# A change to a kernel

A Trainium2 kernel in Tile for eight cores. Each change is traced through the code before it is run; then its result is given, and at the end why.

## The inputs

From the reference program:

~~~python
kernel_name = 'mk_sandwich_d2_jaxref_r8_ad774d'
~~~

The reference program's inputs, by name, type and shape, before any split over the cores:

~~~text
L0_attn_hidden_states: bfloat16 [8, 256, 256]
L0_attn_w_qkv: bfloat16 [256, 768]
L0_attn_b_qkv: bfloat16 [768]
L0_attn_w_proj: bfloat16 [256, 256]
L0_attn_b_proj: bfloat16 [256]
L0_ffn_router_w: bfloat16 [256, 64]
L0_ffn_router_bias: bfloat16 [64]
L0_ffn_wg: bfloat16 [64, 256, 64]
L0_ffn_wu: bfloat16 [64, 256, 64]
L0_ffn_wd: bfloat16 [64, 64, 256]
L0_ffn_swg: bfloat16 [2, 256, 256]
L0_ffn_swu: bfloat16 [2, 256, 256]
L0_ffn_swd: bfloat16 [2, 256, 256]
L1_attn_W_in: bfloat16 [9248, 256]
L1_attn_conv_w: bfloat16 [512, 1, 4]
L1_attn_conv_b: bfloat16 [512]
L1_attn_A_log: bfloat16 [32]
L1_attn_D_param: bfloat16 [512]
L1_attn_dt_bias: bfloat16 [32]
L1_attn_W_out: bfloat16 [256, 512]
L1_ffn_W0: bfloat16 [1024, 256]
L1_ffn_bias0: bfloat16 [1024]
L1_ffn_W1: bfloat16 [256, 1024]
L1_ffn_bias1: bfloat16 [256]
~~~

## The kernel

This version passes the check below. Lines that stand in the diff are not repeated here, as marked.

~~~python
import math
import numpy as np
import ml_dtypes
from concourse import mybir
import concourse.bass as bass
BF = mybir.dt.bfloat16
F32 = mybir.dt.float32
ACTF = mybir.ActivationFunctionType
ALU = mybir.AluOpType
AX = mybir.AxisListType
def input_shard_spec():
    return {"L0_attn_hidden_states": (("core_a", "core_b", "hbm"), None, None)}
def _consts():
    bf = ml_dtypes.bfloat16
# ... lines 15 to 47 stand in the diff
        return bass.AP(tensor=ap1d.tensor, offset=ap1d.offset, ap=[[0, 128], [1, n]])
    from contextlib import ExitStack
    with ExitStack() as es:
        wp = es.enter_context(tc.tile_pool(name="wp", bufs=1))
# ... lines 52 to 90 stand in the diff
        nc.sync.dma_start(out=swu[:], in_=ins["L0_ffn_swu"].rearrange("s (p k) f -> p s k f", k=2))
        swd = wp.tile([128, 4, 256], BF, name="swd")
        nc.sync.dma_start(out=swd[:], in_=ins["L0_ffn_swd"].rearrange("s (m p) d -> p (s m) d", p=128))
# ... lines 94 to 110 stand in the diff
        cw = wp.tile([128, 512, 4], BF, name="cw", tag="ev", bufs=2)
# ... lines 112 to 121 stand in the diff
        wvT = wp.tile([128, 2, 512], BF, name="wvT")
        nc.sync.dma_start_transpose(out=wvT[:], in_=Win[0:512, :])
        wgtT = wp.tile([128, 2, 512], BF, name="wgtT")
        nc.sync.dma_start_transpose(out=wgtT[:], in_=Win[512:1024, :])
        wdtT = wp.tile([128, 2, 32], BF, name="wdtT")
        nc.sync.dma_start_transpose(out=wdtT[:], in_=Win[9216:9248, :])
        wBT, wCT = [], []
        for c in range(4):
            a = wp.tile([128, 2, 1024], BF, name=f"wBT{c}")
            nc.sync.dma_start_transpose(out=a[:], in_=Win[1024 + 1024 * c:2048 + 1024 * c, :])
            b = wp.tile([128, 2, 1024], BF, name=f"wCT{c}")
# ... lines 133 to 168 stand in the diff
            rs = sm.tile([128, 1], F32, name="rs", tag="rs", bufs=4)
            G.tensor_tensor(rs[:], ve[:], mhalf[:], op=ALU.pow)
            return rs
        def stats(src):
            st = sm.tile([128, 6], F32, name="st", tag="st", bufs=4)
            V.bn_stats(out=st[:], in_=src)
            mv = sm.tile([128, 2], F32, name="mv", tag="mv", bufs=4)
            V.bn_aggr(out=mv[:], in_=st[:])
            return mv, rstd(mv)
        def norm(src, dst):
            mv, rs = stats(src)
            V.tensor_scalar(dst, src, mv[:, 0:1], rs[:], op0=ALU.subtract, op1=ALU.mult)
        def post(y, xold, name):
            mv, rs = stats(y)
            tmp = sp.tile([128, 256], F32, name="lnt", tag="lnt")
            V.tensor_scalar(tmp[:], y, mv[:, 0:1], rs[:], op0=ALU.subtract, op1=ALU.mult)
# ... lines 185 to 192 stand in the diff
            o = ps[:, 0:128 * n].rearrange("p (k n) -> p k n", k=n)
            if eng is A:
                A.copy(dst, o)
            else:
# ... lines 197 to 211 stand in the diff
                        PE.matmul(o, w[:, k, 4 * m:4 * m + 4, :], xT[:, k, :], start=(k == 0), stop=False)
# ... lines 213 to 219 stand in the diff
            A.copy(va[:, t, :, 0:16], ps[:, 0:256].rearrange("p (h d) -> p h d", h=16))
            yield
            mx = []
            for kt in range(t + 1):
                K = slice(128 * kt, 128 * kt + 128)
                nm = sm.tile([128, 4, 4], F32, name="nm", tag="nm")
                bks = [wk() for _ in range(4)]
                if kt == t:
                    for i in range(4):
                        PE.matmul(v4(bks[i]), ident, mask.rearrange("p (o n) -> p o n", o=1).broadcast_to([128, 4, 128]), start=True, stop=True)
                for m in range(4):
                    for i in range(4):
                        R = slice(32 * i, 32 * i + 32)
                        PE.matmul(bks[i][:, 128 * m:128 * m + 128], qT[R, m, T], kT[R, m, K], start=(kt != t), stop=True, skip_group_check=True)
                for i in range(4):
# ... lines 235 to 248 stand in the diff
            V.tensor_tensor(q2[:], qT[:, :, T], ps[:, 0:512].rearrange("p (a b) -> p a b", a=4), op=ALU.add)
            yield
            av = acc()
            PE.matmul(av[:, 0:272], ident, zer[:], start=True, stop=True, skip_group_check=True)
            for kt in range(t + 1):
                K = slice(128 * kt, 128 * kt + 128)
                bks = [wk() for _ in range(4)]
                if kt == t:
                    for i in range(4):
                        PE.matmul(v4(bks[i]), mask, ident.rearrange("p (o n) -> p o n", o=1).broadcast_to([128, 4, 128]), start=True, stop=True)
                for m in range(4):
                    for i in range(4):
                        R = slice(32 * i, 32 * i + 32)
                        PE.matmul(bks[i][:, 128 * m:128 * m + 128], kT[R, m, K], q2[R, m, :], start=(kt != t), stop=True, skip_group_check=True)
                for i in range(4):
                    p = rot.tile([128, 4, 128], BF, name="P", tag="P", bufs=7)
                    A.activation(p[:], v4(bks[i]), ACTF.Exp)
                    for m in range(4):
                        h = 4 * m + i
                        PE.matmul(av[:, 17 * h:17 * h + 17], p[:, m, :], va[:, kt, h, :], start=False, stop=True, skip_group_check=True)
                yield
            av3 = av[:, 0:272].rearrange("p (h d) -> p h d", h=16)
            ri = sm.tile([128, 16], F32, name="ri", tag="ri")
            V.reciprocal(ri[:], av3[:, :, 16])
# ... lines 273 to 281 stand in the diff
            X1[t] = post(y[:, 0:256], xb[t][:], "x1")
            yield
        def moe(t):
            x1 = X1[t]
            xn = sp.tile([128, 256], BF, name="xn2", tag="xn", bufs=3)
# ... lines 287 to 295 stand in the diff
            V.tensor_tensor(sel[:], lg[:, 0:64], rbias[:], op=ALU.add)
            m8 = sm.tile([128, 8], F32, name="m8", tag="m8")
            V.max(m8[:], sel[:])
            nmx = sm.tile([128, 1], F32, name="nmx", tag="nmx")
            V.tensor_reduce(nmx[:], lg[:, 0:64], axis=AX.X, op=ALU.max, negate=True)
            ee = sm.tile([128, 64], F32, name="ee", tag="ee")
            A.activation(ee[:], lg[:, 0:64], ACTF.Exp, bias=nmx[:])
            em = sm.tile([128, 64], F32, name="em", tag="em")
            ssum = sm.tile([128, 1], F32, name="ssum", tag="ssum")
# ... lines 305 to 355 stand in the diff
        mst = {}
        def mamba(t):
            x2 = X2[t]
# ... lines 359 to 368 stand in the diff
            PE.matmul(vps[:], onesrow, bB[:, 0:512], start=False, stop=True)
# ... lines 370 to 385 stand in the diff
            A.activation(e1[:], ab[:], ACTF.Exp, scale=-1.0)
            l1 = sm.tile([128, 32], F32, name="l1", tag="l1")
            A.activation(l1[:], e1[:], ACTF.Ln, bias=1.0)
            dt = sm.tile([128, 32], F32, name="dt", tag="dt")
            V.scalar_tensor_tensor(dt[:], dps[:, 0:32], 0.0, l1[:], op0=ALU.max, op1=ALU.add)
# ... lines 391 to 397 stand in the diff
            V.tensor_copy(cum[:], cps[:, 0:32])
            c3 = sp.tile([128, 128], BF, name="c3", tag="c3")
            G.memset(c3[:, 96:128], 0.0)
            V.tensor_copy(c3[:, 0:32], cum[:])
            r1 = sm.tile([128, 32], F32, name="r1", tag="r1")
            V.tensor_tensor(r1[:], cum[:], c3[:, 0:32], op=ALU.subtract)
# ... lines 404 to 410 stand in the diff
                vs = wp.tile([128, 512], BF, name="vs")
                V.tensor_tensor(vs[:].rearrange("p (h d) -> p h d", h=32), val[:].rearrange("p (h d) -> p h d", h=32), es0[:].rearrange("p (h o) -> p h o", o=1).broadcast_to([128, 32, 16]), op=ALU.mult)
                mst["vs"] = vs
            else:
                ec = sm.tile([128, 32], F32, name="ec", tag="ec")
                A.activation(ec[:], cum[:], ACTF.Exp)
            dv = sp.tile([128, 512], BF, name="dv", tag="w1k", bufs=4)
            G.tensor_tensor(dv[:], val[:], Dbc[:], op=ALU.mult)
            yield
            Y = acc()
            PE.matmul(Y[:], ident, dv[:], start=True, stop=True, skip_group_check=True)
# ... lines 422 to 468 stand in the diff
                V.tensor_tensor(yg[:], Y[:], gate[:], op=ALU.mult)
            else:
                y1 = sp.tile([128, 512], F32, name="y1", tag="y1", bufs=1)
                V.tensor_tensor(y1[:].rearrange("p (h d) -> p h d", h=32), Yo[:].rearrange("p (h d) -> p h d", h=32), ec[:].rearrange("p (h o) -> p h o", o=1).broadcast_to([128, 32, 16]), op=ALU.mult)
                y2 = sp.tile([128, 512], F32, name="y2", tag="y2", bufs=1)
# ... lines 474 to 482 stand in the diff
            yield
        every = [wp.tile([128, 8, 256], BF, name=f"every{t}", tag="ev", bufs=2) for t in range(2)]
        mine = wp.tile([128, 2, 256], BF, name="mine")
        def ffn(t):
            x3 = X3[t]
# ... lines 488 to 498 stand in the diff
                    for k in range(2):
                        PE.matmul(o, w0T[k][:, 128 * n:128 * n + 128], xT[:, k, :], start=(k == 0), stop=False)
                    PE.matmul(o, bB[:, 544 + 128 * n:544 + 128 * n + 128], onesrow, start=False, stop=True)
                hh = rot.tile([128, 4, 128], BF, name="hT", tag="P", bufs=7)
# ... lines 503 to 509 stand in the diff
            mv, rs = stats(y[:, 0:256])
            tmp = sp.tile([128, 256], F32, name="lnt", tag="lnt")
            V.tensor_scalar(tmp[:], y[:, 0:256], mv[:, 0:1], rs[:], op0=ALU.subtract, op1=ALU.mult)
            V.tensor_tensor(mine[:, t, :], tmp[:], x3[:], op=ALU.add)
            yield
        X1, X2, X3 = {}, {}, {}
        def run(g, n=1000):
# ... lines 517 to 556 stand in the diff
                cc.remote_dma_broadcast_einops(every[t][:], mine[:, t], remote_sem=s, repeat="R p f -> S p R f")
            for t, s in ((0, s0), (1, s1)):
                cc.wait_inc(s, 16, acquire=[every[t][:]])
        for t in range(2):
            nc.sync.dma_start(out=out[:, 128 * t:128 * t + 128, :].rearrange("r p f -> p r f"), in_=every[t][:])
~~~

## The check

Each version is built for the chip and then run in the instruction-level simulator with its race detector on. The run must end, and the outputs must be finite and agree with the reference within bounds. A version can fail by a data race, a semaphore race, a deadlock, NaN or inf, wrong values, a read of memory that it has not written, or a refusal by the build. The simulator fills memory that was never written with NaN and refuses most reads of bytes that still belong to an earlier tile. Tile gives a tile its slot at its first write; tiles of one tag take their slots in the order in which the code first writes them, while other ready work may be reordered; a deadlock over slots is found when the kernel is built. The race detector takes semaphore waits and drains, with what follows from them, as order. Queue order serves between TensorE's matmuls and transposes, except in the row-tile case below; on another engine it does not order a compute instruction's write after an earlier compute instruction's read, whatever the distance. It also counts as data races, when nothing orders them, two engines on one PSUM bank and 32-partition quadrant, reads included; two matmuls from different row tiles of one tiling mode into one bank and quadrant; and two Pool instructions in which different Q7 cores both read or both write the same 16 partitions, the cores being counted from each operand's start partition. A wait on an engine's compute instruction covers its earlier compute instructions. Most reads of SBUF or PSUM bytes last written under another tensor's name are refused, padding included.

## Change 1, to the kernel above

~~~diff
--- before.py
+++ after.py
@@ -15,33 +15,33 @@
     ident = np.eye(128, dtype=np.float32)
     q = np.arange(128)
     mask = np.where(q[None, :] <= q[:, None], 0.0, -1.0e30).astype(np.float32)
-    posrow = np.zeros((128, 256), np.float32)
-    posrow[0] = 1.0
-    posrow[1] = np.arange(256)
+    rows = np.zeros((2, 1280), np.float32)
+    rows[0, 0:256] = 1.0
+    rows[1, 0:256] = np.arange(256)
     slopes = np.float32([2.0 ** (-0.5 * (i + 1)) for i in range(16)])
-    browq = np.zeros((128, 512), np.float32)
-    browk = np.zeros((128, 512), np.float32)
     for h in range(16):
         r = slopes[h]
         for s in range(3):
             v = np.float32(np.asarray(r, bf))
-            browq[0, 32 * h + 17 + s] = v
+            rows[0, 256 + 32 * h + 17 + s] = v
             r = np.float32(r - v)
-            browk[1, 32 * h + 17 + s] = 1.0
-        browk[0, 32 * h + 16] = 1.0
+            rows[1, 768 + 32 * h + 17 + s] = 1.0
+        rows[0, 768 + 32 * h + 16] = 1.0
     eh = np.zeros((128, 32), np.float32)
     for s in range(3):
         for h in range(32):
             eh[32 * s + h, h] = 1.0
-    big = np.concatenate([ident, mask, posrow, browq, browk, eh], axis=1).astype(bf)
+    big = np.concatenate([ident, mask, eh], axis=1).astype(bf)
+    rows = rows.astype(bf)
     tri = (q[:, None] <= q[None, :]).astype(np.float32)
     tri2 = (q[:, None] > q[None, :]).astype(np.float32)
-    return big, np.concatenate([tri, tri2], axis=1).astype(np.float32)
+    return big, rows, np.concatenate([tri, tri2], axis=1).astype(np.float32)
 def kernel(tc, ins, outs):
     nc = tc.nc
     out = outs[0]
     PE, V, A, G = nc.tensor, nc.vector, nc.scalar, nc.gpsimd
-    cb_np, tri_np = _consts()
+    cb_np, row_np, tri_np = _consts()
+    row_d = nc.inline_tensor(row_np, name="kconst_row")
     cb_d = nc.inline_tensor(cb_np, name="kconst_bf")
     tri_d = nc.inline_tensor(tri_np, name="kconst_f32")
     def bcast(ap1d, n):
@@ -52,39 +52,57 @@
         sp = es.enter_context(tc.tile_pool(name="sp", bufs=2))
         sm = es.enter_context(tc.tile_pool(name="sm", bufs=2))
         rot = es.enter_context(tc.tile_pool(name="rot", bufs=4))
-        stg = es.enter_context(tc.tile_pool(name="stg", bufs=2))
         pw = es.enter_context(tc.tile_pool(name="pw", bufs=4, space=bass.MemoryType.PSUM))
-        pp = es.enter_context(tc.tile_pool(name="pp", bufs=2, space=bass.MemoryType.PSUM))
+        pp = es.enter_context(tc.tile_pool(name="pp", bufs=1, space=bass.MemoryType.PSUM))
         pa = es.enter_context(tc.tile_pool(name="pa", bufs=2, space=bass.MemoryType.PSUM))
         def wk(dt=F32):
             return pw.tile([128, 512 if dt == F32 else 1024], dt, name="wk", tag="wk")
-        def pk(dt=F32):
-            return pp.tile([128, 512 if dt == F32 else 1024], dt, name="pk", tag="pk")
+        def pk(t, dt=F32):
+            return pp.tile([128, 512 if dt == F32 else 1024], dt, name=f"pk{t}", tag=f"pk{t}")
         def acc():
             return pa.tile([128, 512], F32, name="acc", tag="acc")
         x_in = ins["L0_attn_hidden_states"]
-        xb = []
+        cst = wp.tile([128, 288], BF, name="cst")
+        rowc = wp.tile([128, 1280], BF, name="rowc")
+        bA = wp.tile([128, 1024], BF, name="bA")
+        wqkv = wp.tile([128, 2, 768], BF, name="wqkv")
+        va = wp.tile([128, 2, 16, 17], BF, name="va")
+        mhalf = wp.tile([128, 1], F32, name="mhalf")
+        bB = wp.tile([128, 1824], BF, name="bB")
+        zer = wp.tile([128, 272], BF, name="zer")
+        wqp = wp.tile([128, 2, 16, 32], BF, name="wqp", tag="at_wqp")
+        wkp = wp.tile([128, 2, 16, 32], BF, name="wkp", tag="at_wkp")
+        npads = [wp.tile([128, 512], BF, name=f"npad{t}") for t in range(2)]
+        xb = [wp.tile([128, 256], BF, name=f"xb{t}") for t in range(2)]
+        nc.sync.dma_start(out=xb[0][:], in_=x_in[0, 0:128, :])
+        nc.sync.dma_start(out=wqkv[:], in_=ins["L0_attn_w_qkv"].rearrange("(k p) n -> p k n", k=2))
+        G.memset(mhalf[:], -0.5)
+        G.memset(rowc[:], 0.0)
+        V.memset(wkp[:], 0.0)
+        G.memset(wqp[:], 0.0)
+        G.memset(bA[:], 0.0)
+        A.dma_start(out=cst[:], in_=cb_d[:, :])
+        nc.sync.dma_start(out=rowc[0:2, :], in_=row_d[:, :])
+        nc.sync.dma_start(out=bA[0:1, 0:768], in_=ins["L0_attn_b_qkv"].rearrange("(o n) -> o n", o=1))
+        A.dma_start(out=xb[1][:], in_=x_in[0, 128:256, :])
+        nc.sync.dma_start(out=bA[0:1, 768:1024], in_=ins["L0_attn_b_proj"].rearrange("(o n) -> o n", o=1))
+        A.preload_act_table_set("natural_log_exp_and_others")
+        G.memset(va[:], 1.0)
+        G.memset(zer[:], 0.0)
         for t in range(2):
-            xt = wp.tile([128, 256], BF, name=f"xb{t}")
-            nc.sync.dma_start(out=xt[:], in_=x_in[0, 128 * t:128 * t + 128, :])
-            xb.append(xt)
-        cst = wp.tile([128, cb_np.shape[1]], BF, name="cst")
-        nc.sync.dma_start(out=cst[:], in_=cb_d[:, :])
-        ident, mask, posrow = cst[:, 0:128], cst[:, 128:256], cst[:, 256:512]
-        browq, browk, eh = cst[:, 512:1024], cst[:, 1024:1536], cst[:, 1536:1568]
-        onesrow = cst[:, 256:384]
-        wqkv = wp.tile([128, 2, 768], BF, name="wqkv")
-        nc.sync.dma_start(out=wqkv[:], in_=ins["L0_attn_w_qkv"].rearrange("(k p) n -> p k n", k=2))
-        bA = wp.tile([128, 1024], BF, name="bA")
-        G.memset(bA[:], 0.0)
-        nc.sync.dma_start(out=bA[0:1, 0:768], in_=ins["L0_attn_b_qkv"].rearrange("(o n) -> o n", o=1))
-        nc.sync.dma_start(out=bA[0:1, 768:1024], in_=ins["L0_attn_b_proj"].rearrange("(o n) -> o n", o=1))
+            G.memset(npads[t][:], 0.0)
+        G.memset(bB[:], 0.0)
+        ident, mask, eh = cst[:, 0:128], cst[:, 128:256], cst[:, 256:288]
+        posrow, browq, browk = rowc[:, 0:256], rowc[:, 256:768], rowc[:, 768:1280]
+        onesrow = rowc[:, 0:128]
         wproj = wp.tile([128, 2, 256], BF, name="wproj")
         nc.sync.dma_start(out=wproj[:], in_=ins["L0_attn_w_proj"].rearrange("(k p) n -> p k n", k=2))
         rw = wp.tile([128, 2, 64], BF, name="rw")
         nc.sync.dma_start(out=rw[:], in_=ins["L0_ffn_router_w"].rearrange("(p k) n -> p k n", k=2))
         rbias = wp.tile([128, 64], BF, name="rbias")
         nc.sync.dma_start(out=rbias[:], in_=bcast(ins["L0_ffn_router_bias"][:], 64))
+        alog = wp.tile([128, 32], BF, name="alog")
+        nc.sync.dma_start(out=alog[:], in_=bcast(ins["L1_attn_A_log"][:], 32))
         swg = wp.tile([128, 2, 2, 256], BF, name="swg")
         nc.sync.dma_start(out=swg[:], in_=ins["L0_ffn_swg"].rearrange("s (p k) f -> p s k f", k=2))
         swu = wp.tile([128, 2, 2, 256], BF, name="swu")
@@ -94,17 +112,14 @@
         NCH = 8
         wg, wu, wd = [], [], []
         for c in range(NCH):
-            a = stg.tile([128, 8, 2, 64], BF, name="wga", tag="wga")
+            a = wp.tile([128, 8, 2, 64], BF, name=f"wg{c}")
             nc.sync.dma_start(out=a[:], in_=ins["L0_ffn_wg"][8 * c:8 * c + 8].rearrange("e (p k) f -> p e k f", k=2))
-            b = stg.tile([128, 8, 2, 64], BF, name="wua", tag="wua")
+            b = wp.tile([128, 8, 2, 64], BF, name=f"wu{c}")
             nc.sync.dma_start(out=b[:], in_=ins["L0_ffn_wu"][8 * c:8 * c + 8].rearrange("e (p k) f -> p e k f", k=2))
-            d = wp.tile([128, 4, 256], BF, name=f"wd{c}", tag=f"wd{c}")
+            d = wp.tile([128, 4, 256], BF, name=f"wd{c}")
             nc.sync.dma_start(out=d[:], in_=ins["L0_ffn_wd"][8 * c:8 * c + 8].rearrange("(m e) f d -> (e f) m d", e=2))
-            for (lst, src, nm) in ((wg, a, "wgr"), (wu, b, "wur")):
-                r = wp.tile([128, 4, 2, 128], BF, name=f"{nm}{c}", tag=f"{nm}{c}")
-                for k in range(2):
-                    G.tensor_copy(r[:, :, k, :].rearrange("p m (e f) -> p m e f", e=2).bitcast(mybir.dt.uint32), src[:].rearrange("p (m e) k f -> p m e k f", e=2)[:, :, :, k, :].bitcast(mybir.dt.uint32))
-                lst.append(r)
+            wg.append(a)
+            wu.append(b)
             wd.append(d)
         tri = wp.tile([128, 256], F32, name="tri")
         nc.sync.dma_start(out=tri[:], in_=tri_d[:, :])
@@ -112,10 +127,6 @@
         nc.sync.dma_start(out=cw[:].rearrange("p a b -> p (a b)"), in_=bcast(ins["L1_attn_conv_w"][:, :, :].flatten(), 2048))
         Dbc = wp.tile([128, 512], BF, name="Dbc")
         nc.sync.dma_start(out=Dbc[:], in_=bcast(ins["L1_attn_D_param"][:], 512))
-        alog = wp.tile([128, 32], BF, name="alog")
-        nc.sync.dma_start(out=alog[:], in_=bcast(ins["L1_attn_A_log"][:], 32))
-        bB = wp.tile([128, 1824], BF, name="bB")
-        G.memset(bB[:], 0.0)
         for nm, o, n in (("L1_attn_conv_b", 0, 512), ("L1_attn_dt_bias", 512, 32), ("L1_ffn_bias0", 544, 1024), ("L1_ffn_bias1", 1568, 256)):
             nc.sync.dma_start(out=bB[0:1, o:o + n], in_=ins[nm].rearrange("(o n) -> o n", o=1))
         Win = ins["L1_attn_W_in"]
@@ -133,36 +144,24 @@
             nc.sync.dma_start_transpose(out=b[:], in_=Win[5120 + 1024 * c:6144 + 1024 * c, :])
             wBT.append(a)
             wCT.append(b)
-        woT = wp.tile([128, 4, 256], BF, name="woT", tag="wd0")
+        woT = wp.tile([128, 4, 256], BF, name="woT")
         nc.sync.dma_start_transpose(out=woT[:], in_=ins["L1_attn_W_out"][:, :])
         w0T = []
         w1T = []
         for k in range(2):
-            a = wp.tile([128, 1, 1024], BF, name=f"w0T{k}", tag=f"w{'gu'[k]}r0")
+            a = wp.tile([128, 1, 1024], BF, name=f"w0T{k}")
             nc.sync.dma_start_transpose(out=a[:], in_=ins["L1_ffn_W0"][:, 128 * k:128 * k + 128])
             w0T.append(a[:, 0, :])
-            a = wp.tile([128, 4, 256], BF, name=f"w1T{k}", tag=f"w{'gu'[k]}r1")
+            a = wp.tile([128, 4, 256], BF, name=f"w1T{k}")
             nc.sync.dma_start_transpose(out=a[:], in_=ins["L1_ffn_W1"][:, 512 * k:512 * k + 512])
             w1T.append(a)
-        mhalf = wp.tile([128, 1], F32, name="mhalf")
-        G.memset(mhalf[:], -0.5)
-        wqp = wp.tile([128, 2, 16, 32], BF, name="wqp", tag="at_wqp")
-        wkp = wp.tile([128, 2, 16, 32], BF, name="wkp", tag="at_wkp")
-        G.memset(wqp[:], 0.0)
-        V.memset(wkp[:], 0.0)
         for k in range(2):
-            V.tensor_scalar(wqp[:, k, :, 0:16], wqkv[:, k, 0:256].rearrange("p (h d) -> p h d", h=16), 1.0 / 16.0, None, op0=ALU.mult)
             V.tensor_copy(wkp[:, k, :, 0:16], wqkv[:, k, 256:512].rearrange("p (h d) -> p h d", h=16))
-        V.tensor_scalar(browq[0:1].rearrange("p (h c) -> p h c", h=16)[:, :, 0:16], bA[0:1, 0:256].rearrange("p (h d) -> p h d", h=16), 1.0 / 16.0, None, op0=ALU.mult)
+            A.mul(wqp[:, k, :, 0:16], wqkv[:, k, 0:256].rearrange("p (h d) -> p h d", h=16), 1.0 / 16.0)
         V.tensor_copy(browk[0:1].rearrange("p (h c) -> p h c", h=16)[:, :, 0:16], bA[0:1, 256:512].rearrange("p (h d) -> p h d", h=16))
-        zer = wp.tile([128, 272], BF, name="zer")
-        G.memset(zer[:], 0.0)
-        selc = wp.tile([128, 64, 64], BF, name="selc")
-        G.tensor_copy(selc[:], ident[:, 0:64].rearrange("p (e o) -> p e o", o=1).broadcast_to([128, 64, 64]))
+        A.mul(browq[0:1].rearrange("p (h c) -> p h c", h=16)[:, :, 0:16], bA[0:1, 0:256].rearrange("p (h d) -> p h d", h=16), 1.0 / 16.0)
         qT = wp.tile([128, 4, 256], BF, name="qT", tag="at_qT")
         kT = wp.tile([128, 4, 256], BF, name="kT", tag="at_kT")
-        va = wp.tile([128, 2, 16, 17], BF, name="va")
-        G.memset(va[:], 1.0)
         def rstd(mv):
             ve = sm.tile([128, 1], F32, name="ve", tag="ve", bufs=4)
             V.tensor_scalar(ve[:], mv[:, 1:2], 1e-5, None, op0=ALU.add)
@@ -185,8 +184,8 @@
             xn = sp.tile([128, 256], F32, name=name, tag=name)
             V.tensor_tensor(xn[:], tmp[:], xold, op=ALU.add)
             return xn
-        def transT(src_aps, dst, eng):
-            ps = pk(BF)
+        def transT(t, src_aps, dst, eng):
+            ps = pk(t, BF)
             n = len(src_aps)
             for i, s in enumerate(src_aps):
                 PE.transpose(ps[:, 128 * i:128 * i + 128], s, ident)
@@ -197,15 +196,17 @@
                 V.tensor_copy(dst, o)
         def v4(ps):
             return ps[:].rearrange("p (a b) -> p a b", a=4)
-        Pt = {}
+        wj = wp.tile([128, 4, 2, 512], BF, name="wj")
+        aexp = wp.tile([128, 32], F32, name="aexp")
+        A.activation(aexp[:], alog[:], ACTF.Exp)
         def attn(t):
             T = slice(128 * t, 128 * t + 128)
             xn = sp.tile([128, 256], BF, name="xn1", tag="xn", bufs=3)
             norm(xb[t][:], xn[:])
             xT = sp.tile([128, 2, 128], BF, name="x1T", tag="xT", bufs=4)
-            transT([xn[:, 0:128], xn[:, 128:256]], xT[:], V)
+            transT(t, [xn[:, 0:128], xn[:, 128:256]], xT[:], V)
             for (w, br, dst) in ((wkp, browk, kT), (wqp, browq, qT)):
-                ps = pk()
+                ps = wk()
                 for m in range(4):
                     o = ps[:, 128 * m:128 * m + 128]
                     for k in range(2):
@@ -213,7 +214,7 @@
                     PE.matmul(o, br[:, 128 * m:128 * m + 128], posrow[:, T], start=False, stop=True)
                 A.copy(dst[:, :, T], v4(ps))
                 yield
-            ps = pk()
+            ps = pk(t)
             for k in range(2):
                 PE.matmul(ps[:, 0:256], xT[:, k, :], wqkv[:, k, 512:768], start=(k == 0), stop=False)
             PE.matmul(ps[:, 0:256], onesrow, bA[:, 512:768], start=False, stop=True)
@@ -235,14 +236,13 @@
                     V.tensor_reduce(nm[:, :, i], v4(bks[i]), axis=AX.X, op=ALU.max, negate=True)
                 mx.append(nm)
                 yield
-            npad = sp.tile([128, 512], BF, name="npad", tag="w1k", bufs=4)
-            G.memset(npad[:], 0.0)
+            npad = npads[t]
             dst = npad[:].rearrange("p (a b) -> p a b", a=16)[:, :, 16]
             if t == 0:
                 V.tensor_copy(dst, mx[0][:].rearrange("p a b -> p (a b)"))
             else:
                 V.tensor_tensor(dst, mx[0][:].rearrange("p a b -> p (a b)"), mx[1][:].rearrange("p a b -> p (a b)"), op=ALU.min)
-            ps = pk(BF)
+            ps = pk(t, BF)
             for m in range(4):
                 PE.transpose(ps[:, 128 * m:128 * m + 128], npad[:, 128 * m:128 * m + 128], ident)
             q2 = sp.tile([128, 4, 128], BF, name="q2", tag="w1k", bufs=4)
@@ -273,9 +273,9 @@
             at = sp.tile([128, 256], BF, name="at", tag="at")
             V.tensor_tensor(at[:].rearrange("p (h d) -> p h d", h=16), av3[:, :, 0:16], ri[:].rearrange("p (h o) -> p h o", o=1).broadcast_to([128, 16, 16]), op=ALU.mult)
             aT = sp.tile([128, 2, 128], BF, name="aT", tag="xT", bufs=4)
-            transT([at[:, 0:128], at[:, 128:256]], aT[:], V)
-            yield
-            y = pk()
+            transT(t, [at[:, 0:128], at[:, 128:256]], aT[:], V)
+            yield
+            y = pk(t)
             for k in range(2):
                 PE.matmul(y[:, 0:256], aT[:, k, :], wproj[:, k, :], start=(k == 0), stop=False)
             PE.matmul(y[:, 0:256], onesrow, bA[:, 768:1024], start=False, stop=True)
@@ -287,9 +287,9 @@
             norm(x1[:], xn[:])
             xn_k = xn[:].rearrange("p (n k) -> p k n", k=2)
             xT = sp.tile([128, 2, 128], BF, name="x2T", tag="xT", bufs=4)
-            transT([xn_k[:, 0, :], xn_k[:, 1, :]], xT[:], V)
-            yield
-            lg = pk()
+            transT(t, [xn_k[:, 0, :], xn_k[:, 1, :]], xT[:], V)
+            yield
+            lg = pk(t)
             for k in range(2):
                 PE.matmul(lg[:, 0:64], xT[:, k, :], rw[:, k, :], start=(k == 0), stop=(k == 1))
             sel = sm.tile([128, 64], F32, name="sel", tag="sel")
@@ -305,51 +305,44 @@
             V.scalar_tensor_tensor(em[:], sel[:], m8[:, 3:4], ee[:], op0=ALU.is_ge, op1=ALU.mult, accum_out=ssum[:])
             rsum = sm.tile([128, 1], F32, name="rsum", tag="rsum")
             V.reciprocal(rsum[:], ssum[:])
-            cmb = sp.tile([128, 128], BF, name="cmb", tag="cmb")
-            G.memset(cmb[:], 0.0)
-            V.tensor_scalar(cmb[:, 0:64], em[:], rsum[:], None, op0=ALU.mult)
-            cT = sp.tile([128, 1, 128], BF, name="cT", tag="cT")
-            transT([cmb[:]], cT[:], V)
+            cmb = sm.tile([128, 64], F32, name="cmb", tag="cmb")
+            V.tensor_scalar(cmb[:], em[:], rsum[:], None, op0=ALU.mult)
             yield
             y = acc()
-            first = True
-            for ci, c in enumerate([NCH] + list(range(NCH))):
-                g, u = wk(), wk()
-                for (ps, w, sw) in ((g, wg, swg), (u, wu, swu)):
-                    for j in range(4):
+            order = [NCH] + list(range(NCH))
+            hs = {}
+            for ci in range(NCH + 2):
+                if ci <= NCH:
+                    c = order[ci]
+                    g, u = wk(), wk()
+                    for (ps, w, sw) in ((g, wg, swg), (u, wu, swu)):
                         for k in range(2):
-                            if c < NCH:
-                                lhs = w[c][:, j, k, :]
-                            else:
-                                lhs = sw[:, j // 2, k, 128 * (j % 2):128 * (j % 2) + 128]
-                            PE.matmul(ps[:, 128 * j:128 * j + 128], lhs, xT[:, k, :], start=(k == 0), stop=(k == 1))
-                sg = rot.tile([128, 512], BF, name="sg", tag="ra")
-                A.activation(sg[:], g[:], ACTF.Silu)
-                h = rot.tile([128, 512], BF, name="h", tag="P", bufs=7)
-                if c < NCH:
-                    cbk = wk()
-                    for j in range(4):
-                        m = 4 * c + j
-                        lhs = selc[:, 2 * m:2 * m + 2, :]
-                        PE.matmul(cbk[:, 128 * j:128 * j + 128], lhs, cT[:, 0, :], start=True, stop=True)
+                            rhs = w[c][:, :, k, :] if c < NCH else sw[:, :, k, :]
+                            PE.matmul(ps[:], xT[:, k, :], rhs, start=(k == 0), stop=(k == 1))
+                    sg = rot.tile([128, 512], BF, name="sg", tag="ra")
+                    A.activation(sg[:], g[:], ACTF.Silu)
                     gu = rot.tile([128, 512], BF, name="gu", tag="rb")
                     V.tensor_tensor(gu[:], sg[:], u[:], op=ALU.mult)
-                    V.tensor_tensor(h[:], gu[:], cbk[:], op=ALU.mult)
-                else:
-                    V.tensor_tensor(h[:], sg[:], u[:], op=ALU.mult)
-                for j in range(4):
-                    rhs = wd[c][:, j, :] if c < NCH else swd[:, j, :]
-                    PE.matmul(y[:, 0:256], h[:, 128 * j:128 * j + 128], rhs, start=first, stop=(ci == NCH and j == 3))
-                    first = False
+                    if c < NCH:
+                        h = rot.tile([128, 512], BF, name="h", tag="rc")
+                        G.tensor_tensor(h[:].rearrange("p (e f) -> p e f", e=8), gu[:].rearrange("p (e f) -> p e f", e=8), cmb[:, 8 * c:8 * c + 8].rearrange("p (e o) -> p e o", o=1).broadcast_to([128, 8, 64]), op=ALU.mult)
+                    else:
+                        h = gu
+                    hs[ci] = h
+                if ci > 0:
+                    c = order[ci - 1]
+                    h = hs.pop(ci - 1)
+                    hT = rot.tile([128, 4, 128], BF, name="hT", tag="P", bufs=7)
+                    transT(t, [h[:, 128 * j:128 * j + 128] for j in range(4)], hT[:], A if ci % 2 else V)
+                    for j in range(4):
+                        rhs = wd[c][:, j, :] if c < NCH else swd[:, j, :]
+                        PE.matmul(y[:, 0:256], hT[:, j, :], rhs, start=(ci == 1 and j == 0), stop=(ci == NCH + 1 and j == 3))
+                if t == 0 and 2 <= ci:
+                    j, k = (ci - 2) // 2, (ci - 2) % 2
+                    G.tensor_tensor(wj[:, j, k, :], wvT[:, k, :], cw[:, :, j], op=ALU.mult)
                 yield
             X2[t] = post(y[:, 0:256], x1[:], "x2")
             yield
-        wj = wp.tile([128, 4, 2, 512], BF, name="wj")
-        for j in range(4):
-            for k in range(2):
-                G.tensor_tensor(wj[:, j, k, :], wvT[:, k, :], cw[:, :, j], op=ALU.mult)
-        aexp = wp.tile([128, 32], F32, name="aexp")
-        A.activation(aexp[:], alog[:], ACTF.Exp)
         x3T = wp.tile([128, 2, 259], BF, name="x3T")
         G.memset(x3T[:, :, 0:3], 0.0)
         BT0 = [wp.tile([128, 8, 128], BF, name=f"BT0_{i}", tag=f"at_{n}") for i, n in enumerate(("wqp", "wkp", "qT", "kT"))]
@@ -359,10 +352,10 @@
             xn = sp.tile([128, 256], BF, name="xn3", tag="xn", bufs=3)
             norm(x2[:], xn[:])
             o0 = 3 + 128 * t
-            transT([xn[:, 0:128], xn[:, 128:256]], x3T[:, :, o0:o0 + 128], V)
+            transT(t, [xn[:, 0:128], xn[:, 128:256]], x3T[:, :, o0:o0 + 128], V)
             xt = [x3T[:, k, o0:o0 + 128] for k in range(2)]
             yield
-            vps = pk()
+            vps = wk()
             for j in range(4):
                 for k in range(2):
                     PE.matmul(vps[:], x3T[:, k, 128 * t + j:128 * t + j + 128], wj[:, j, k, :], start=(j == 0 and k == 0), stop=False)
@@ -370,16 +363,17 @@
             val = sp.tile([128, 512], BF, name="val", tag="val")
             A.activation(val[:], vps[:], ACTF.Silu)
             yield
-            gps = pk()
+            gps = wk()
             for k in range(2):
                 PE.matmul(gps[:], xt[k], wgtT[:, k, :], start=(k == 0), stop=(k == 1))
             gate = sp.tile([128, 512], BF, name="gate", tag="gate")
             A.activation(gate[:], gps[:], ACTF.Silu)
             yield
-            dps = pk()
+            dps = pk(t)
             for k in range(2):
                 PE.matmul(dps[:, 0:32], xt[k], wdtT[:, k, :], start=(k == 0), stop=False)
             PE.matmul(dps[:, 0:32], onesrow, bB[:, 512:544], start=False, stop=True)
+            A.preload_act_table_set("natural_log_exp_and_others")
             ab = sm.tile([128, 32], F32, name="ab", tag="ab")
             A.activation(ab[:], dps[:, 0:32], ACTF.Abs)
             e1 = sm.tile([128, 32], F32, name="e1", tag="e1")
@@ -391,7 +385,7 @@
             ld = sm.tile([128, 32], F32, name="ld", tag="ld")
             V.scalar_tensor_tensor(ld[:], dt[:], -1.0, aexp[:], op0=ALU.mult, op1=ALU.mult)
             yield
-            cps = pk()
+            cps = pk(t)
             PE.matmul(cps[:, 0:32], tri[:, 0:128], ld[:], start=True, stop=True)
             PE.matmul(cps[:, 32:64], tri[:, 128:256], ld[:], start=True, stop=True)
             cum = sm.tile([128, 32], F32, name="cum", tag="cum")
@@ -404,7 +398,7 @@
             V.tensor_copy(c3[:, 32:64], r1[:])
             V.tensor_tensor(c3[:, 64:96], r1[:], c3[:, 32:64], op=ALU.subtract)
             cT = sp.tile([128, 1, 128], BF, name="cumT", tag="cumT")
-            transT([c3[:]], cT[:], V)
+            transT(t, [c3[:]], cT[:], V)
             if t == 0:
                 es0 = sm.tile([128, 32], F32, name="es0", tag="es0")
                 A.activation(es0[:], cps[:, 32:64], ACTF.Exp)
@@ -422,47 +416,58 @@
             if t == 1:
                 Yo = acc()
                 PE.matmul(Yo[:], ident, zer[:, 0:1].broadcast_to([128, 512]), start=True, stop=True, skip_group_check=True)
-            for g in range(8):
-                c, o = g // 2, 512 * (g % 2)
-                bp, cp = wk(), wk()
-                for (ps, w) in ((bp, wBT), (cp, wCT)):
-                    for j in range(4):
-                        for k in range(2):
-                            PE.matmul(ps[:, 128 * j:128 * j + 128], w[c][:, k, o + 128 * j:o + 128 * j + 128], xt[k], start=(k == 0), stop=(k == 1))
-                if t == 0:
-                    BT = BT0[g // 2][:, 4 * (g % 2):4 * (g % 2) + 4, :]
-                else:
-                    BT = rot.tile([128, 4, 128], BF, name="BT", tag="BT", bufs=2)[:]
-                A.copy(BT, v4(bp))
-                CT = rot.tile([128, 4, 128], BF, name="CT", tag="ra")
-                A.copy(CT[:], v4(cp))
-                db = wk()
-                for j in range(4):
-                    h = 4 * g + j
-                    PE.matmul(db[:, 128 * j:128 * j + 128], eh[:, h:h + 1].broadcast_to([128, 128]), cT[:, 0, :], start=True, stop=True)
-                df = rot.tile([128, 4, 128], F32, name="df", tag="df", bufs=2)
-                cm = rot.tile([128, 4, 128], F32, name="cm", tag="cm", bufs=1)
-                G.affine_select(cm[:], cum[:, 4 * g:4 * g + 4].rearrange("p (h o) -> p h o", o=1).broadcast_to([128, 4, 128]), [[0, 4], [1, 128]], ALU.is_ge, 1.0e30, base=0, channel_multiplier=-1)
-                V.tensor_tensor(df[:], v4(db), cm[:], op=ALU.subtract)
-                L = rot.tile([128, 4, 128], BF, name="L", tag="rb")
-                A.activation(L[:], df[:], ACTF.Exp)
-                cbp = wk()
-                for j in range(4):
-                    PE.matmul(cbp[:, 128 * j:128 * j + 128], BT[:, j, :], CT[:, j, :], start=True, stop=True)
-                M = rot.tile([128, 4, 128], BF, name="M", tag="P", bufs=7)
-                V.tensor_tensor(M[:], v4(cbp), L[:], op=ALU.mult)
-                for j in range(4):
-                    h = 4 * g + j
-                    PE.matmul(Y[:, 16 * h:16 * h + 16], M[:, j, :], val[:, 16 * h:16 * h + 16], start=False, stop=True, skip_group_check=True)
-                if t == 1:
-                    cop = wk()
-                    for j in range(4):
-                        PE.matmul(cop[:, 128 * j:128 * j + 128], BT0[g // 2][:, 4 * (g % 2) + j, :], CT[:, j, :], start=True, stop=True)
-                    Mo = rot.tile([128, 4, 128], BF, name="Mo", tag="P", bufs=7)
-                    A.copy(Mo[:], v4(cop))
+            st = {}
+            for gi in range(9):
+                if gi < 8:
+                    g = gi
+                    c, o = g // 2, 512 * (g % 2)
+                    bp, cp = wk(), wk()
+                    for (ps, w) in ((bp, wBT), (cp, wCT)):
+                        for j in range(4):
+                            for k in range(2):
+                                PE.matmul(ps[:, 128 * j:128 * j + 128], w[c][:, k, o + 128 * j:o + 128 * j + 128], xt[k], start=(k == 0), stop=(k == 1))
+                    if t == 0:
+                        BT = BT0[g // 2][:, 4 * (g % 2):4 * (g % 2) + 4, :]
+                    else:
+                        BT = rot.tile([128, 4, 128], BF, name="BT", tag="BT", bufs=3)[:]
+                    A.copy(BT, v4(bp))
+                    CT = rot.tile([128, 4, 128], BF, name="CT", tag="ra")
+                    A.copy(CT[:], v4(cp))
+                    db = pk(t)
                     for j in range(4):
                         h = 4 * g + j
-                        PE.matmul(Yo[:, 16 * h:16 * h + 16], Mo[:, j, :], mst["vs"][:, 16 * h:16 * h + 16], start=False, stop=True, skip_group_check=True)
+                        PE.matmul(db[:, 128 * j:128 * j + 128], eh[:, h:h + 1].broadcast_to([128, 128]), cT[:, 0, :], start=True, stop=True)
+                    df = rot.tile([128, 4, 128], F32, name="df", tag="df", bufs=2)
+                    cm = rot.tile([128, 4, 128], F32, name="cm", tag="cm", bufs=2)
+                    G.affine_select(cm[:], cum[:, 4 * g:4 * g + 4].rearrange("p (h o) -> p h o", o=1).broadcast_to([128, 4, 128]), [[0, 4], [1, 128]], ALU.is_ge, 1.0e30, base=0, channel_multiplier=-1)
+                    V.tensor_tensor(df[:], v4(db), cm[:], op=ALU.subtract)
+                    L = rot.tile([128, 4, 128], BF, name="L", tag="rb")
+                    A.activation(L[:], df[:], ACTF.Exp)
+                    st[g] = (BT, CT, L)
+                if gi > 0:
+                    g = gi - 1
+                    BT, CT, L = st.pop(g)
+                    cbp = wk()
+                    for j in range(4):
+                        PE.matmul(cbp[:, 128 * j:128 * j + 128], BT[:, j, :], CT[:, j, :], start=True, stop=True)
+                    M = rot.tile([128, 4, 128], BF, name="M", tag="P", bufs=7)
+                    V.tensor_tensor(M[:], v4(cbp), L[:], op=ALU.mult)
+                    if t == 1:
+                        cop = wk()
+                        for j in range(4):
+                            PE.matmul(cop[:, 128 * j:128 * j + 128], BT0[g // 2][:, 4 * (g % 2) + j, :], CT[:, j, :], start=True, stop=True)
+                        Mo = rot.tile([128, 4, 128], BF, name="Mo", tag="rc")
+                        if g % 4 == 3:
+                            A.copy(Mo[:], v4(cop))
+                        else:
+                            V.tensor_copy(Mo[:], v4(cop))
+                    for j in range(4):
+                        h = 4 * g + j
+                        PE.matmul(Y[:, 16 * h:16 * h + 16], M[:, j, :], val[:, 16 * h:16 * h + 16], start=False, stop=True, skip_group_check=True)
+                    if t == 1:
+                        for j in range(4):
+                            h = 4 * g + j
+                            PE.matmul(Yo[:, 16 * h:16 * h + 16], Mo[:, j, :], mst["vs"][:, 16 * h:16 * h + 16], start=False, stop=True, skip_group_check=True)
                 yield
             yg = sp.tile([128, 512], BF, name="yg", tag="w1k", bufs=4)
             if t == 0:
@@ -474,9 +479,9 @@
                 V.tensor_tensor(y2[:], Y[:], y1[:], op=ALU.add)
                 V.tensor_tensor(yg[:], y2[:], gate[:], op=ALU.mult)
             yT = sp.tile([128, 4, 128], BF, name="yT", tag="w1k", bufs=4)
-            transT([yg[:, 128 * i:128 * i + 128] for i in range(4)], yT[:], V)
-            yield
-            yo = pk()
+            transT(t, [yg[:, 128 * i:128 * i + 128] for i in range(4)], yT[:], V)
+            yield
+            yo = pk(t)
             for i in range(4):
                 PE.matmul(yo[:, 0:256], yT[:, i, :], woT[:, i, :], start=(i == 0), stop=(i == 3))
             X3[t] = post(yo[:, 0:256], x2[:], "x3")
@@ -488,11 +493,11 @@
             xn = sp.tile([128, 256], BF, name="xn4", tag="xn", bufs=3)
             norm(x3[:], xn[:])
             xT = sp.tile([128, 2, 128], BF, name="x4T", tag="xT", bufs=4)
-            transT([xn[:, 0:128], xn[:, 128:256]], xT[:], V)
+            transT(t, [xn[:, 0:128], xn[:, 128:256]], xT[:], V)
             hT = []
             for g in range(2):
                 yield
-                ps = pk()
+                ps = pk(t)
                 for j in range(4):
                     n = 4 * g + j
                     o = ps[:, 128 * j:128 * j + 128]
@@ -503,7 +508,7 @@
                 A.activation(hh[:], v4(ps), ACTF.Gelu)
                 hT.append(hh)
             yield
-            y = pk()
+            y = pk(t)
             for n in range(8):
                 PE.matmul(y[:, 0:256], hT[n // 4][:, n % 4, :], w1T[n // 4][:, n % 4, :], start=(n == 0), stop=False)
             PE.matmul(y[:, 0:256], onesrow, bB[:, 1568:1824], start=False, stop=True)
@@ -517,40 +522,14 @@
             for _ in range(n):
                 if next(g, "end") == "end":
                     return
-        aA, aB = attn(0), attn(1)
-        run(aA, 1)
-        for _ in range(14):
-            run(aB, 1)
-            run(aA, 1)
-        run(aA)
-        mA = moe(0)
-        run(mA, 2)
-        run(aB)
-        mB = moe(1)
-        run(mB, 2)
-        run(mA, 3)
-        for _ in range(5):
-            run(mB, 1)
-            run(mA, 1)
-        run(mA)
-        sA = mamba(0)
-        for _ in range(5):
-            run(sA, 1)
-            run(mB, 1)
-        run(mB)
-        sB = mamba(1)
-        run(sA, 1)
-        for _ in range(5):
-            run(sA, 1)
-            run(sB, 1)
-        run(sA)
-        fA = ffn(0)
-        for _ in range(4):
-            run(sB, 2)
-            run(fA, 1)
-        run(fA)
-        run(sB)
-        run(ffn(1))
+        gens = {"a": [attn(0), attn(1)], "m": [moe(0), moe(1)], "s": [mamba(0), mamba(1)], "f": [ffn(0), ffn(1)]}
+        def go(spec):
+            for w in spec.split():
+                run(gens[w[0]]["AB".index(w[1])], int(w[2:] or 1))
+        go("aA1 aA2 aB1 aA2 aB2 aA1 aB1 aA1 aB1 aB1 aA1 aB1 aA1 mA2 aB1 mA1 aB1 mA1 aB1 mA1 aB1 mB1 mA1 mB1 mA1")
+        go("mA1 mB1 mA1 mB1 mA1 mB1 mA1 mB1 mA9 mB1 sA1 mB1 sA2 mB1 mB1 sA1 mB1 mB9")
+        go("sA1 sA2 sB1 sA1 sB2 sA2 sB1 sA2 sB1 sA9")
+        go("sB3 fA1 sB3 fA1 sB9 fA9 fB9")
         with tc.collective(replica_groups=[list(range(8))], shared_outs=[every[0][:], every[1][:]], sems=2) as cc:
             s0, s1 = cc.sems
             for t, s in ((0, s0), (1, s1)):
~~~

### Trace

1. The hunks, in order.
 - `_consts`: `posrow`, `browq` and `browk` become `rows` [2,1280]; `big` shrinks to 288 columns.
 - Setup: pool `stg` goes; `pp` gets bufs=1 with tags `pk0`/`pk1`. Tiles `cst`, `rowc`, `npads`, `bB`, `zer` and `va` move to the front, and some loads go to `A.dma_start`.
 - Expert weights: `wg{c}`/`wu{c}` are used as loaded, without the Pool repack.
 - `woT`, `w0T` and `w1T` lose their shared tags; `selc` goes; `wqp` and `browq` are scaled on ScalarE.
 - `transT` and `pk` take t; the kT/qT projections use `wk`.
 - moe: tokens sit on partitions, `cmb` is F32, `h` is multiplied on Pool and transposed into `hT`, one trip late; `wj` is built inside it.
 - mamba: `vps`/`gps` use `wk`, `db` uses `pk`; the group loop is pipelined over 9 trips; new tag `rc`, BT bufs 3, cm bufs 2.
 - ffn uses `pk(t)`; the schedule becomes `go` strings.

2. Constants. Is a row missing? `G.memset(rowc[:], 0.0)` covers all partitions, then the DMA writes rows 0:2, then V and A fill columns 0:16 of each head in row 0. Row 1 of `onesrow` is 0..127, but it meets row 1 of `bA` and `bB`, which their memsets leave zero. `cst` is 128+128+32 = 288 columns, and `eh` is 256:288. All these writers use the tile's own name, so the reads are defined.

3. PSUM banks: `pw` 4, `pk0` 1, `pk1` 1, `pa` 2, which is 8 of 8. The Trainium skill's PSUM page gives eight 2 KiB banks; every F32 tile is 512 columns and every BF tile 1024, one bank each.

4. Can one `pk` buffer deadlock? In mamba, `cps = pk(t)` is written, `cum` is copied out, and `transT(t, [c3[:]], cT[:], V)` writes the next `pk0` tile. Only afterwards in the code comes `A.activation(es0[:], cps[:, 32:64], ACTF.Exp)`. The transpose must wait for `cps` to be released, and the release needs `es0`. `es0` needs the two `cps` matmuls, the earlier `cum` copy that reads the same bank, and its own slot, not the transpose, so it is ready work that may go first. No cycle forms. For t=1 nothing reads `cps` after the transpose. The other uses (`lg`, `dps`, `db`, `yo`, `y` and each `ps` taken from `pk(t)`) are all read before the next `pk(t)` write.

5. Schedule counts. attn A yields 8 times and B 10; the first `go` line gives A 1+2+2+1+1+1 = 8 before the ending call, and `mA2` follows X1[0]. B reaches X1[1] at its tenth step, before `mB1`. mA makes 7 steps on line one and 4 on line two, then `mA9` ends its 13. `sA1` comes after that, so X2[0] and all of `wj` exist. mB ends at `mB9`, before `sB1`. sA takes 4 steps on line two, then 1+2+1+2+2, and `sA9` ends its 16; `fA1` follows. sB takes 1+2+1+1, then 3+3, and `sB9` ends it; `fB9` follows. Every dictionary entry is set before its use.

6. `acc` slots: avA, avB, moe yA, moe yB, mamba Y0, Y1, Yo. yA needs avA, read at A's seventh step; yB needs avB, read at B's ninth. Y0 needs yA, finished in `mA9`. Yo of sB is requested after `sA9`, when Y0 has been read out. Each release stands on earlier code.

7. moe arithmetic. For c<8, `w[c][:, :, k, :]` is [128,8,64], 512 columns in one bank; the contraction is feature 2p+k on both sides, by `"(p k)"` and `"p (n k) -> p k n"`. Column 64e+f of `h` is scaled by `cmb[:, 8c+e]`. Transposed block j holds experts 2j and 2j+1, matching `(e f) m d` with m=j. For the shared trip, block j is s=j//2, half j%2, which is `swd`'s `(s m)`.
 Trips: ci=0 builds only; ci=1 consumes the shared chunk with start=True; ci=5 consumes c=3; ci=9 consumes c=7 with stop=True. `wj` indices run (0,0) to (3,1) over ci 2..9, eight writes.

8. Engine legality of the new Pool multiply: `h`, `gu` and `cmb` are all in SBUF, starting at partition 0, so each Q7 core keeps its own 16 partitions. `gu` is a copy out of PSUM made by V, so Pool never touches PSUM. The builder's handling of `preload_act_table_set` is not documented; it names a shipped set and writes no tile.

9. mamba pipeline. Trip 0 builds g=0; trip 4 builds 4 and consumes 3; trip 8 consumes 7 only. At most two BT, CT and L are live, against 3, 4 and 4 slots. `wk` takes bp, cp, cbp and, for t=1, cop, at most four per trip, and none depends on a later one. Y and Yo each keep their own bank with an opening start=True, and later matmuls have start=False, as accumulation needs.
 `npads[t]` is memset once and only column 16 of each 32 is written, so the transposed padding is zero.

10. SBUF space, in bytes per partition with 32-byte padding.
 - `wp`: constants, biases, qkv, `at_*`, npads and xb 24832; wproj, rw, rbias and alog 1472; shared weights 6144; wg/wu 32768; wd 16384; tri, ev and Dbc 10240; wvT, wgtT and wdtT 4224; wBT/wCT 32768; woT, w0T and w1T 10240; wj, aexp and x3T 9376; vs and mine 2048. Sum 150496.
 - `sp`: 26112. `rot`: ra, rb and rc 12288, P 7168, BT 3072, df 4096, cm 4096, which is 30720. `sm`: 5376.
 - Total 212704. The Trainium skill's SBUF page gives about 208 KiB usable, about 212,800. That leaves about 100 bytes. The growth over the passing code is 2560: −8192 stg, −8192 selc, −512 cT, +10240, +2048, +4096, +1024, +2048. It fits on this sum, though narrowly, and any small further reserve would decide it.

11. Weighing. No unordered access, unwritten read or slot cycle was found; values follow the same algebra. The riskiest new access is the `pk0` transpose placed ahead of the `es0` read, closed by `es0` not depending on the transpose. The remaining doubt is the narrow SBUF margin, a refusal by the build if it is consumed. The forecast is that the version passes.

Verdict before the run: it passes the check (chance of passing: 77 in 100).

### Result

The version passed the check.

## Why change 1 passed

A near version produced NaN or inf:

~~~text
concourse.bass_interp.WorkerFailure: Worker process crashed during simulation: 1 (exit code 1), 2 (exit code 1), 3 (exit code 1), 4 (exit code 1), 5 (exit code 1), 6 (exit code 1), 7 (exit code 1), 8 (exit code 1)
Worker 1 raised bass_rust.NonfiniteError: dt.float32@wk_406_set:[[512, 128], [1, 512]]_acted has 4 nonfinite elements, 0.006103515625%
(The other workers' errors are in this exception's `raised`, and on stderr.)
~~~

From that version to this one:

~~~diff
--- before.py
+++ after.py
@@ -27,5 +27,5 @@
             r = np.float32(r - v)
             rows[1, 768 + 32 * h + 17 + s] = 1.0
-        rows[0, 256 + 32 * h + 16] = 1.0
+        rows[0, 768 + 32 * h + 16] = 1.0
     eh = np.zeros((128, 32), np.float32)
     for s in range(3):
~~~

The new packed `rows` could most easily break in its column offsets. `browk` is `rowc[:, 768:1280]`, so `rows[0, 768 + 32 * h + 16] = 1.0` puts a 1 in lane 16 of every head of `kT`. `browq` has 0 there, so the first score pass gains nothing from the lane. The second pass uses `q2`, which adds the transposed `npad`, whose lane 16 holds the negated row maximum. The product of the two lanes subtracts that maximum before `A.activation(p[:], v4(bks[i]), ACTF.Exp)`.

The near version wrote `rows[0, 256 + 32 * h + 16]`, inside `browq`. Lane 16 of `kT` was then 0 and the maximum was lost. Lanes 17 to 19 still give slope times key position. For head 0 the slope is about 0.7071, so keys 126 and 127 give about 89.1 and 89.8, past the fp32 limit of `Exp` near 88.7. Under the mask these keys make three elements; key 125, at about 88.4, can add a fourth. The message reports 4 nonfinite elements in an activated `wk` tile, likely tile 0's head-0 bank, though it names neither. The rule, that `Exp` needs the shifted score, comes from the code.

On a chip. No chip run of this version is shown, and a pass in the simulator leaves that open.

The trace in hindsight. The forecast was right, but the decisive lane was never tested. Step 2 asked whether a row was missing and closed on the memset and the ownership of the bytes; it did not follow offset 768 plus 16 to the subtraction of the maximum. Step 8 is false where it says "`gu` is a copy out of PSUM made by V": the code has `V.tensor_tensor(gu[:], sg[:], u[:], op=ALU.mult)`, a product of SBUF `sg` and PSUM `u`; the conclusion about Pool stands. The other counts recount: 8 and 10 attention steps, 13 moe, 16 mamba, seven `acc` tiles, 212704 bytes against about 212,800. The pass settles the doubt about the narrow SBUF margin and the undocumented `preload_act_table_set`, which step 8 left unproved.

To carry over. When constants are packed into one row tensor with offsets, follow each special column through its slice to the matmul lane that uses it, above all the lane that subtracts the maximum before `Exp`.
